# A change to a kernel

A Trainium2 kernel in Tile for eight cores. Each change is traced through the code before it is run; then its result is given, and at the end why.

## The inputs

From the reference program:

~~~python
kernel_name = 'mk_macaron_d1_jaxref_r8_ae5849'
~~~

The reference program's inputs, by name, type and shape, before any split over the cores:

~~~text
L0_attn_x: bfloat16 [1, 2048, 128]
L0_attn_Wqkv: bfloat16 [128, 384]
L0_attn_Wproj: bfloat16 [128, 128]
L0_ffn_Wqkv: bfloat16 [6, 128, 3072]
L0_ffn_q_scale: bfloat16 [6, 64]
L0_ffn_k_scale: bfloat16 [6, 64]
L0_ffn_Wo: bfloat16 [6, 1024, 128]
L0_ffn_ln_g: bfloat16 [6, 128]
L0_ffn_ln_b: bfloat16 [6, 128]
L0_ffn_W1: bfloat16 [6, 128, 682]
L0_ffn_b1: bfloat16 [6, 682]
L0_ffn_W2: bfloat16 [6, 341, 128]
L0_ffn_b2: bfloat16 [6, 128]
~~~

## The kernel

This version passes the check below.

~~~python
import numpy as np
import ml_dtypes
import concourse.bass as bass
import concourse.tile as tile
from concourse import mybir
F32 = mybir.dt.float32
BF = mybir.dt.bfloat16
OP = mybir.AluOpType
AF = mybir.ActivationFunctionType
AX = mybir.AxisListType.X
DEPTH = 6
HALF = 341
NEG = -30000.0
SHARD = ("core_a", "core_b", "hbm")
def input_shard_spec():
    return {
        "L0_attn_x": (None, SHARD, None),
        "L0_ffn_Wo": (None, SHARD, None),
    }
def _constants():
    p = np.arange(128)
    c = {}
    c["ident"] = np.eye(128)
    c["center"] = np.eye(128) - 1.0 / 128
    c["mean"] = np.full((128, 128), 1.0 / 128)
    c["ones"] = np.ones((128, 128))
    c["headsum"] = (p[:, None] // 32 == p[None, :] // 32).astype(float)
    lsel = np.zeros((128, 2, 128))
    for t in range(2):
        for hf in range(2):
            w = t + 2 * hf
            lsel[32 * w : 32 * w + 32, t, 64 * hf : 64 * hf + 64] = 1
    c["lsel"] = lsel.reshape(128, -1)
    c["i32"] = (p[:, None] % 32 == np.arange(32)[None, :]).astype(float)
    t = p % 32
    k = np.arange(64)
    masks = {}
    masks["masks"] = np.where((k[None] >= t[:, None]) & (k[None] <= t[:, None] + 32), 0.0, NEG)
    i = np.arange(32)
    kk = p % 64
    mt = np.where((kk[:, None] >= i[None]) & (kk[:, None] <= i[None] + 32), 0.0, NEG)
    masks["maskt"] = mt
    ls = np.zeros((128, 32))
    ls[:64, :] = 1
    ls[:64, 1] = 0
    ls[64:, 1] = 1
    c["sums"] = ls
    sub = np.zeros((128, 4, 128))
    for j in range(4):
        sub[32 * j, j, :64] = -1
        sub[32 * j + 1, j, 64:] = -1
    c["sub"] = sub.reshape(128, -1)
    offs, cols, n = {}, [], 0
    for key, v in c.items():
        offs[key] = (n, n + v.shape[1])
        n += v.shape[1]
        cols.append(v)
    const = np.concatenate(cols, 1).astype(ml_dtypes.bfloat16)
    percore = np.zeros((8, 128, 1024 + 512))
    half = np.arange(0, 64, 2, dtype=np.float64)
    inv_freq = 1.0 / 10000.0 ** (half / 64)
    base = (half + 0.4 * 64) / (1.4 * 64)
    for r in range(8):
        tt = 256 * r + np.arange(256)
        fr = tt[None, :] * inv_freq[:, None]
        z = base[:, None] ** ((tt[None, :] - 1024) / 16.0)
        four = np.stack([np.cos(fr) * z, np.sin(fr) * z, np.cos(fr) / z, np.sin(fr) / z], 1)
        percore[r, :, :1024] = np.tile(four.reshape(32, 1024), (4, 1))
        full = np.zeros((128, 512))
        for g in range(2):
            for ch in range(2):
                for_s = masks["masks"].copy()
                for_t = masks["maskt"].copy()
                if r == 0 and ch == 0:
                    for_s[:32, :32] = NEG
                full[:, (2 * g + ch) * 64 : (2 * g + ch) * 64 + 64] = for_s
                for t2 in range(2):
                    m = for_t.copy()
                    if r == 0 and ch == 0 and t2 == 0:
                        m[:32] = NEG
                    o = 256 + 128 * t2 + (2 * g + ch) * 32
                    full[:, o : o + 32] = m
        percore[r, :, 1024:1536] = full
    percore = percore.reshape(8 * 128, -1).astype(ml_dtypes.bfloat16)
    y = np.arange(3968) - 1920
    caus = np.where(y[None, :] <= p[:, None], 0.0, NEG)
    xx = np.arange(3968) - 1920
    caust = np.where(p[:, None] <= xx[None, :], 0.0, NEG)
    return const, offs, percore, caus.astype(ml_dtypes.bfloat16), caust.astype(ml_dtypes.bfloat16)
def kernel(tc, ins, outs):
    nc = tc.nc
    const_np, offs, percore_np, caus_np, caust_np = _constants()
    d_const = nc.inline_tensor(const_np)
    d_core = nc.inline_tensor(percore_np)
    d_caus = nc.inline_tensor(caus_np)
    d_caust = nc.inline_tensor(caust_np)
    pid = nc.partition_id()
    x_in = ins["L0_attn_x"]
    Wqkv, Wo = ins["L0_ffn_Wqkv"], ins["L0_ffn_Wo"]
    out = outs[0]
    import contextlib
    with contextlib.ExitStack() as es:
        ec = es.enter_context
        cst = ec(tc.sbuf_pool(name="cst", bufs=1))
        wk = ec(tc.sbuf_pool(name="wk", bufs=2))
        wk3 = ec(tc.sbuf_pool(name="wk3", bufs=4))
        ps = ec(tc.psum_pool(name="ps", bufs=4))
        ps2 = ec(tc.psum_pool(name="ps2", bufs=2))
        ET = mybir.EngineType
        ec(tc.manual_schedule(engines={ET.PE, ET.Activation, ET.DVE, ET.Pool}))
        V, S, G, T = nc.vector, nc.scalar, nc.gpsimd, nc.tensor
        x0n = wk.tile([128, 2, 128], BF, name="x0n", tag="io", bufs=3)
        nc.sync.dma_start(out=x0n[:], in_=x_in.rearrange("o (t p) c -> p (o t) c", p=128))
        const = cst.tile(list(const_np.shape), BF, name="const")
        nc.sync.dma_start(out=const[:], in_=d_const[:, :])
        def C(name, n=None):
            a, b = offs[name]
            v = const[:, a:b]
            return v if n is None else v.rearrange("p (n m) -> p n m", n=n)
        core = cst.tile([128, 1536], BF, name="core")
        nc.sync.dma_start(out=core[:], in_=d_core[bass.ds(pid * 128, 128), :])
        btab = core[:, 0:1024].rearrange("p (n t) -> p n t", n=4)
        mask = core[:, 1024:1536]
        ident = C("ident")
        qrow = cst.tile([12, 64], BF, name="qrow")
        nc.scalar.dma_start(out=qrow[0:6, :], in_=ins["L0_ffn_q_scale"][:, :])
        nc.scalar.dma_start(out=qrow[6:12, :], in_=ins["L0_ffn_k_scale"][:, :])
        lnrow = cst.tile([12, 128], BF, name="lnrow")
        nc.scalar.dma_start(out=lnrow[0:6, :], in_=ins["L0_ffn_ln_g"][:, :])
        nc.scalar.dma_start(out=lnrow[6:12, :], in_=ins["L0_ffn_ln_b"][:, :])
        b2row = cst.tile([DEPTH, 128], BF, name="b2row")
        nc.scalar.dma_start(out=b2row[:], in_=ins["L0_ffn_b2"][:, :])
        b1r = cst.tile([DEPTH, 2, 342], BF, name="b1r")
        nc.gpsimd.memset(b1r[:], 0.0)
        nc.scalar.dma_start(out=b1r[:, :, 0:HALF], in_=ins["L0_ffn_b1"].rearrange("l (n h) -> l n h", n=2))
        wvwo = wk.tile([128, 2176], BF, name="wvwo", tag="wqkraw", bufs=2)
        wv = wvwo[:, 0:768].rearrange("p (l d) -> p l d", l=DEPTH)
        wo = wvwo[:, 768:1536].rearrange("p (l d) -> p l d", l=DEPTH)
        nc.gpsimd.dma_start(out=wv, in_=Wqkv[:, :, bass.ds(pid * 128 + 2048, 128)].rearrange("l c d -> c l d"))
        nc.scalar.dma_start(out=wo, in_=Wo.rearrange("l d c -> d l c"))
        wqk, wqkraw, w1p, w2 = [], [], [], []
        for l in range(DEPTH):
            a = wk.tile([128, 2176], BF, name="wqkraw", bufs=2)
            nc.sync.dma_start(out=a[:, 0:2048], in_=Wqkv[l, :, 0:2048])
            wqkraw.append(a)
            wqk.append(cst.tile([128, 2, 4, 2, 4, 32], BF, name=f"wqk{l}"))
            b = cst.tile([128, 2, 342], BF, name=f"w1p{l}")
            nc.vector.memset(b[:, :, HALF:342], 0.0)
            nc.sync.dma_start(out=b[:, :, 0:HALF], in_=ins["L0_ffn_W1"][l, :, :].rearrange("c (n h) -> c n h", n=2))
            w1p.append(b)
            d = cst.tile([114, 3, 128], BF, name=f"w2_{l}")
            nc.sync.dma_start(out=d[:, 0:2, :], in_=ins["L0_ffn_W2"][l, 0:228, :].rearrange("(j p) c -> p j c", p=114))
            nc.sync.dma_start(out=d[0:113, 2, :], in_=ins["L0_ffn_W2"][l, 228:341, :])
            w2.append(d)
        wattn = cst.tile([128, 384], BF, name="wattn")
        nc.sync.dma_start(out=wattn[:], in_=ins["L0_attn_Wqkv"][:, :])
        wproj = cst.tile([128, 128], BF, name="wproj")
        nc.sync.dma_start(out=wproj[:], in_=ins["L0_attn_Wproj"][:, :])
        eps = cst.tile([128, 1], F32, name="eps")
        G.memset(eps[:], 1e-5)
        tiny = cst.tile([128, 1], F32, name="tiny")
        G.memset(tiny[:], 1e-30)
        ones_bf = C("ones")
        NL = 2 * DEPTH
        rx = [cst.tile([128, 9, 34], BF, name=f"rx{i}") for i in range(DEPTH)] * 2
        rk = [cst.tile([128, 9, 2, 128], BF, name=f"rk{i}") for i in range(DEPTH)] * 2
        rf = [cst.tile([128, 9, 2], BF, name=f"rf{i}") for i in range(DEPTH)] * 2
        for i in range(DEPTH):
            G.memset(rx[i][:, 0, :], 0.0)
            G.memset(rk[i][:, 0, :, :], 0.0)
            G.memset(rf[i][:, 0, :], 0.0)
        wvo = [cst.tile([128, 8, 256], BF, name=f"wvo{l}") for l in range(DEPTH)]
        xg = cst.tile([128, 8, 256], BF, name="xg")
        xgn = cst.tile([128, 8, 2, 128], BF, name="xgn")
        og = cst.tile([128, 8, 2, 128], BF, name="og")
        xs1 = [cst.tile([128, 290], BF, name=f"xs1_{i}") for i in range(2)]
        xs2 = [cst.tile([128, 258], BF, name=f"xs2_{i}") for i in range(2)]
        for i in range(2):
            G.memset(xs1[i][:, 288:290], 0.0)
            G.memset(xs2[i][:, 256:258], 0.0)
        shared = rx[:DEPTH] + rk[:DEPTH] + rf[:DEPTH] + wvo + [xg, xgn, og]
        nsem = 4 * NL + DEPTH + 3
        cc = ec(tc.collective(replica_groups=[list(range(8))], shared_outs=[t[:] for t in shared], sems=nsem))
        sem_iter = iter(cc.sems)
        def bcast(dst_ap, dst_tile, src, pat="R p f -> S p R f"):
            sem = next(sem_iter)
            cc.remote_dma_broadcast_einops(dst_ap, src, remote_sem=sem, repeat=pat)
            cc.wait_inc(sem, 16, acquire=[dst_tile[:]])
        for l in range(DEPTH):
            tp = ps.tile([128, 512], BF, name="tp", tag="sm")
            T.transpose(tp[:, 0:128], wv[:, l, :], ident)
            wvt = wk.tile([128, 128], BF, name="wvt")
            V.tensor_copy(wvt[:], tp[:, 0:128])
            mine = wk.tile([128, 2, 128], BF, name="wvo_mine", bufs=3)
            for h in range(2):
                pv = ps.tile([128, 512], F32, name="pv", tag="sm")
                T.matmul(pv[:, 0:128], lhsT=wvt[64 * h : 64 * h + 64, :], rhs=wo[64 * h : 64 * h + 64, l, :], start=True, stop=True)
                V.tensor_copy(mine[:, h, :], pv[:, 0:128])
            bcast(wvo[l][:], wvo[l], mine[:].rearrange("p h c -> p (h c)"))
        tabs = [cst.tile([128, 8, 256], BF, name=f"tab{l}") for l in range(DEPTH)]
        tq = ps.tile([128, 512], BF, name="tq", tag="sm")
        T.transpose(tq[0:64, 0:12], qrow[:], ident[0:12, 0:12])
        T.transpose(tq[:, 16:28], lnrow[:], ident[0:12, 0:12])
        qst = cst.tile([64, 12], BF, name="qst")
        V.tensor_copy(qst[:], tq[0:64, 0:12])
        lnc = cst.tile([128, 12], F32, name="lnc")
        V.tensor_copy(lnc[:], tq[:, 16:28])
        lnbm = cst.tile([128, DEPTH, DEPTH], BF, name="lnbm")
        G.memset(lnbm[:], 0.0)
        for l in range(DEPTH):
            V.tensor_copy(lnbm[:, l, l : l + 1], tq[:, 22 + l : 23 + l])
        qrep = ps.tile([128, 512], F32, name="qrep", tag="sm")
        sel4 = cst.tile([64, 2, 4, 32], BF, name="sel4")
        for p_ in range(2):
            V.tensor_copy(
                sel4[:, p_, :, :],
                ident[0:64, 32 * p_ : 32 * p_ + 32].unsqueeze(1).broadcast_to([64, 4, 32]),
            )
            T.matmul(qrep[:, 12 * p_ : 12 * p_ + 12], lhsT=sel4[:, p_, :, :].rearrange("k r f -> k (r f)"), rhs=qst[:], start=True, stop=True)
        qsc = cst.tile([128, 2, 12], F32, name="qsc")
        V.tensor_copy(qsc[:].rearrange("p a b -> p (a b)"), qrep[:, 0:24])
        def prep_layer(l):
            e = V if l == 0 else G
            t = tabs[l]
            raw = wqkraw[l][:, 0:2048].rearrange("c (q g r p f) -> c q g r p f", q=2, g=4, r=4, p=2)
            for qk in range(2):
                for p_ in range(2):
                    e.tensor_copy(wqk[l][:, qk, :, p_, :, :], raw[:, qk, :, :, p_, :])
            for qk in range(2):
                for p_ in range(2):
                    sc = qsc[:, p_, 6 * qk + l : 6 * qk + l + 1]
                    for j in range(2):
                        f = (8.0 if qk == 0 else 1.0) * (-1.0 if j == 1 and p_ == 1 else 1.0)
                        e.tensor_scalar(t[:, 4 * j + 2 * qk + p_, :], btab[:, 2 * qk + j, :], sc, f, OP.mult, OP.mult)
        def prep_bias():
            bp = ps2.tile([128, 2, 512], F32, name="bp", tag="ss")
            for l in range(DEPTH):
                for n in range(2):
                    T.matmul(bp[0:DEPTH, n, 0:342], lhsT=lnbm[:, l, :], rhs=w1p[l][:, n, :], start=(l == 0), stop=(l == DEPTH - 1))
            V.tensor_tensor(b1r[:], bp[0:DEPTH, :, 0:342], b1r[:], OP.add)
        def prep_mid():
            wt = ps.tile([128, 512], BF, name="wt", tag="sm")
            for j in range(3):
                T.transpose(wt[:, 128 * j : 128 * j + 128], wattn[:, 128 * j : 128 * j + 128], ident)
            wts = cst.tile([128, 384], BF, name="wts")
            V.tensor_copy(wts[:], wt[:, 0:384])
            gp = ps.tile([128, 512], F32, name="gp", tag="sm")
            T.matmul(gp[:, 0:128], lhsT=wts[:, 0:128], rhs=wts[:, 128:256], start=True, stop=True)
            T.matmul(gp[:, 128:256], lhsT=wts[:, 256:384], rhs=wproj[:], start=True, stop=True)
            gq = cst.tile([128, 128], BF, name="gq")
            wvp = cst.tile([128, 128], BF, name="wvp")
            V.tensor_scalar(gq[:], gp[:, 0:128], 128.0**-0.5, None, OP.mult)
            V.tensor_copy(wvp[:], gp[:, 128:256])
            return gq, wvp
        def onehot(l):
            return ident[0:DEPTH, l : l + 1].broadcast_to([DEPTH, 128])
        def layernorm(src_bf, dst, n=128, gain=None):
            xc = ps.tile([128, 512], F32, name="xc", tag="sm")
            T.matmul(xc[:, 0:n], lhsT=C("center"), rhs=src_bf, start=True, stop=True)
            sq = wk.tile([128, 128], BF, name="lnsq")
            S.activation(sq[:, 0:n], xc[:, 0:n], AF.Square)
            T.matmul(xc[:, 256 : 256 + n], lhsT=C("mean"), rhs=sq[:, 0:n], start=True, stop=True)
            lnv = wk.tile([128, 128], F32, name="lnv")
            S.activation(lnv[:, 0:n], xc[:, 256 : 256 + n], AF.Ln, bias=eps[:, 0:1])
            rstd = wk.tile([128, 128], F32, name="rstd")
            S.activation(rstd[:, 0:n], lnv[:, 0:n], AF.Exp, scale=-0.5)
            if gain is None:
                V.tensor_tensor(dst, xc[:, 0:n], rstd[:, 0:n], OP.mult)
            else:
                V.scalar_tensor_tensor(dst, xc[:, 0:n], gain, rstd[:, 0:n], OP.mult, OP.mult)
        def write_shift(dst, x, off, c):
            o = off + 128 * c
            V.tensor_copy(dst[0:64, o : o + 128], x[0:64, :])
            S.activation(dst[64:128, o + 1 : o + 129], x[64:128, :], AF.Copy)
        x_stack = [cst.tile([128, 128], F32, name=f"xst{c}") for c in range(2)]
        x_res = [cst.tile([128, 128], F32, name=f"xrs{c}") for c in range(2)]
        S.preload_act_table_set("natural_log_exp_and_others")
        def attention(i, l, xs, prep):
            bcast(rx[i][:, 1:9, 0:33], rx[i], xs[:, 256:289])
            tab = tabs[l]
            W = wqk[l]
            xsn = wk.tile([128, 2, 2, 128], BF, name="xsn")
            qkt, ysbs = {}, {}
            def halo_x():
                V.tensor_copy(xs[64:128, 32:33], rx[i][64:128, bass.ds(pid, 1), 32:33].rearrange("p a t -> p (a t)"))
                V.tensor_copy(xs[:, 0:32], rx[i][:, bass.ds(pid, 1), 0:32].rearrange("p a t -> p (a t)"))
            def values():
                for c in (1, 0):
                    xt = ps.tile([128, 512], BF, name="xt", tag="sm")
                    for t in range(2):
                        T.transpose(xt[:, 128 * t : 128 * t + 128], xs[:, 128 * c + 32 * t : 128 * c + 32 * t + 128], ident)
                    S.activation(xsn[:, c, :, :].rearrange("p t f -> p (t f)"), xt[:, 0:256], AF.Copy)
            sbs, rbss, sss, pns = {}, {}, {}, {}
            def project(g):
                sb = wk.tile([128, 2, 2, 256], BF, name="sb", bufs=3)
                sbs[g] = sb
                for qk in range(2):
                    pq = ps.tile([128, 512], F32, name="pq", tag="sm")
                    for c in (1, 0):
                        for p_ in range(2):
                            o = p_ * 256 + 128 * c
                            T.matmul(
                                pq[:, o : o + 128], lhsT=W[:, qk, g, p_, :, :].rearrange("c r f -> c (r f)"),
                                rhs=xs[:, 32 + 128 * c : 160 + 128 * c], start=True, stop=True,
                            )
                    S.activation(sb[:, qk, :, :].rearrange("p a t -> p (a t)"), pq[:], AF.Copy)
            def norms(g):
                sb = sbs[g]
                sq = wk.tile([128, 2, 2, 256], BF, name="sq", tag="t", bufs=5)
                V.tensor_tensor(sq[:], sb[:], sb[:], OP.mult)
                n2 = ps.tile([128, 2, 256], F32, name="n2", tag="sm")
                for p_ in range(2):
                    T.matmul(n2[:], lhsT=C("headsum"), rhs=sq[:, :, p_, :], start=(p_ == 0), stop=(p_ == 1))
                ln2 = wk.tile([128, 2, 256], F32, name="ln2", bufs=1)
                S.activation(ln2[:], n2[:], AF.Ln, bias=tiny[:, 0:1])
                rbs = wk.tile([128, 2, 256], BF, name="rbs")
                rbss[g] = rbs
                S.activation(rbs[:], ln2[:], AF.Exp, scale=-0.5)
            def rotate(g):
                u = g // 2
                if g % 2 == 0:
                    qkt[u] = wk.tile([128, 2, 2, 2, 288], BF, name="qkt")
                sb, rbs = sbs[g], rbss[g]
                V.tensor_scalar(rbs[:], rbs[:], 1e12, None, OP.min)
                qn = wk.tile([128, 2, 2, 256], BF, name="qn", tag="t", bufs=5)
                V.tensor_tensor(qn[:], sb[:], rbs[:].unsqueeze(2).broadcast_to([128, 2, 2, 256]), OP.mult)
                us = []
                for j in range(2):
                    u_ = wk.tile([128, 2, 2, 256], BF, name=f"u{j}", tag="t", bufs=5)
                    V.tensor_tensor(u_[:].rearrange("p q a t -> p (q a t)"), qn[:].rearrange("p q a t -> p (q a t)"), tab[:, 4 * j : 4 * j + 4, :].rearrange("p n t -> p (n t)"), OP.mult)
                    us.append(u_)
                V.tensor_tensor(qkt[u][:, g % 2, :, :, 32:288], us[0][:], us[1][:, :, ::-1, :], OP.add)
                if g % 2 == 1:
                    ksend = wk.tile([128, 128], BF, name="ksend")
                    G.tensor_copy(ksend[:].rearrange("p (g a t) -> p g a t", g=2, a=2), qkt[u][:, :, 1, :, 256:288])
                    bcast(rk[i][:, 1:9, u, :], rk[i], ksend[:])
            def halo_k(u):
                G.tensor_copy(
                    qkt[u][:, :, 1, :, 0:32],
                    rk[i][:, bass.ds(pid, 1), u, :].rearrange("p o (g a t) -> p (o g) a t", g=2, a=2),
                )
            def scores(u, rr):
                ss = ps2.tile([128, 2, 512], F32, name="ss")
                sss[u, rr] = ss
                for b in range(2):
                    T.matmul(ss[:, b, :], lhsT=ident, rhs=mask, start=True, stop=False, skip_group_check=True)
                inner = [(c, w) for c in (1, 0) for w in (3, 2, 1, 0) if (c, w) != (0, 0)]
                for kind, wins in ((0, inner), (1, inner), (0, [(0, 0)]), (1, [(0, 0)])):
                    for c, w in wins:
                        for g in range(2):
                            for a in range(2):
                                for b in range(2):
                                    r = 2 * rr + b
                                    rows = slice(32 * r, 32 * r + 32)
                                    t0 = 128 * c + 32 * w
                                    q_ = qkt[u][rows, g, 0, a, 32 + t0 : 64 + t0]
                                    k_ = qkt[u][rows, g, 1, a, t0 : t0 + 64]
                                    t, hf = w % 2, w // 2
                                    if kind == 0:
                                        o = 64 * (2 * g + c)
                                        T.matmul(
                                            ss[32 * w : 32 * w + 32, b, o : o + 64], lhsT=q_, rhs=k_,
                                            start=False, stop=False, tile_position=(32 * r, 32 * w), skip_group_check=True,
                                        )
                                    else:
                                        o = 256 + 128 * t + 32 * (2 * g + c)
                                        T.matmul(
                                            ss[64 * hf : 64 * hf + 64, b, o : o + 32], lhsT=k_, rhs=q_,
                                            start=False, stop=False, tile_position=(32 * r, 64 * hf), skip_group_check=True,
                                        )
            pes = {}
            def rowmax(u, rr):
                ss = sss[u, rr]
                nm = wk.tile([128, 8], BF, name="nm")
                V.tensor_reduce(nm[:].rearrange("p (b n) -> p b n", b=2), ss[:, :, 0:256].rearrange("p b (n k) -> p b n k", n=4), AX, OP.max, negate=True)
                dm = wk.tile([128, 8, 32], BF, name="dm")
                G.tensor_tensor(dm[:], C("i32").unsqueeze(1).broadcast_to([128, 8, 32]), nm[:].unsqueeze(2).broadcast_to([128, 8, 32]), OP.mult)
                for b in range(2):
                    for t in range(2):
                        o = 256 + 128 * t
                        T.matmul(ss[:, b, o : o + 128], lhsT=C("lsel", 2)[:, t, :], rhs=dm[:, 4 * b : 4 * b + 4, :].rearrange("p n i -> p (n i)"), start=False, stop=False, skip_group_check=True)
                pe = wk.tile([128, 2, 256], BF, name="pe")
                pes[u, rr] = pe
                S.activation(pe[:], ss[:, :, 256:512], AF.Exp)
            def normalize(u, rr):
                ss, pe = sss[u, rr], pes[u, rr]
                lp = ps.tile([128, 512], F32, name="lp", tag="sm")
                for j in range(4):
                    b, t = j // 2, j % 2
                    T.matmul(lp[32 * j : 32 * j + 32, 0:128], lhsT=C("sums"), rhs=pe[:, b, 128 * t : 128 * t + 128], start=True, stop=True, tile_position=(0, 32 * j))
                lnl = wk.tile([128, 128], BF, name="lnl")
                S.activation(lnl[:], lp[:, 0:128], AF.Ln)
                for j in range(4):
                    b, t = j // 2, j % 2
                    o = 256 + 128 * t
                    T.matmul(ss[:, b, o : o + 128], lhsT=C("sub", 4)[:, j, :], rhs=lnl[:], start=False, stop=True, skip_group_check=True)
                pn = wk.tile([128, 2, 2, 2, 2, 32], BF, name="pn")
                pns[u, rr] = pn
                S.activation(pn[:].rearrange("p b t g c n -> p b (t g c n)"), ss[:, :, 256:512], AF.Exp)
            def weigh(u, rr):
                pn = pns[u, rr]
                ysb = wk3.tile([128, 2, 512], BF, name="ysb")
                ysbs[u, rr] = ysb
                for hf in range(2):
                    y = ps.tile([128, 512], F32, name="y", tag="sm")
                    for c in range(2):
                        for t in range(2):
                            o = (2 * c + t) * 128
                            T.matmul(
                                y[:, o : o + 128].rearrange("p (b g n) -> p b g n", b=2, g=2),
                                lhsT=xsn[64 * hf : 64 * hf + 64, c, t, :],
                                rhs=pn[64 * hf : 64 * hf + 64, :, t, :, c, :],
                                start=True, stop=True,
                            )
                    (S.copy if hf == 0 else V.tensor_copy)(ysb[:, hf, :], y[:])
            def finish():
                po = ps.tile([128, 512], F32, name="po", tag="sm")
                k_ = 0
                for u in range(2):
                    for rr in range(2):
                        for b in range(2):
                            for g in range(2):
                                h = 4 * (2 * u + g) + 2 * rr + b
                                o = b * 64 + g * 32
                                T.matmul(
                                    po[:, 0:256].rearrange("p (w i) -> p w i", w=8),
                                    lhsT=wvo[l][:, h // 2, 128 * (h % 2) : 128 * (h % 2) + 128],
                                    rhs=ysbs[u, rr][:].rearrange("p f (ct k i) -> p (f ct) k i", ct=4, k=4)[:, :, 2 * b + g, :],
                                    start=(k_ == 0), stop=(k_ == 15),
                                )
                                k_ += 1
                pov = po[:, 0:256].rearrange("p (f c n) -> p f c n", f=2, c=2)
                for c in (1, 0):
                    xv = x_stack[c][:].rearrange("p (f n) -> p f n", f=2)
                    V.tensor_tensor(xv, pov[:, :, c, :], xv, OP.add)
                    write_shift(xs2[i % 2], x_stack[c], 0, c)
                    if c == 1:
                        bcast(rf[i][:, 1:9, 0:1], rf[i], xs2[i % 2][:, 256:257])
            halo_x()
            project(0)
            project(1)
            values()
            norms(0)
            norms(1)
            project(2)
            if prep is not None:
                prep()
            rotate(0)
            norms(2)
            project(3)
            rotate(1)
            norms(3)
            halo_k(0)
            scores(0, 0)
            rotate(2)
            scores(0, 1)
            rowmax(0, 0)
            normalize(0, 0)
            rotate(3)
            rowmax(0, 1)
            weigh(0, 0)
            normalize(0, 1)
            halo_k(1)
            scores(1, 0)
            weigh(0, 1)
            rowmax(1, 0)
            scores(1, 1)
            normalize(1, 0)
            rowmax(1, 1)
            weigh(1, 0)
            normalize(1, 1)
            weigh(1, 1)
            finish()
        def ffn(i, l, last):
            xs = xs2[i % 2]
            gate, xns, hps = {}, {}, {}
            for c in (1, 0):
                hps[c] = ps2.tile([128, 2, 512], F32, name="hp", tag="ss")
                for n in (1, 0):
                    for j in range(3):
                        T.matmul(hps[c][0:114, n, 128 * j : 128 * j + 128], lhsT=b1r[:, n, 114 * j : 114 * j + 114], rhs=onehot(l), start=(j == 0), stop=False, skip_group_check=True)
            for c in (1, 0):
                if c == 0:
                    V.tensor_copy(xs[64:128, 0:1], rf[i][64:128, bass.ds(pid, 1), 0:1].rearrange("p a t -> p (a t)"))
                xn = wk.tile([128, 128], BF, name="xn")
                layernorm(xs[:, 128 * c : 128 * c + 128], xn[:], gain=lnc[:, l : l + 1])
                xns[c] = xn
            for c in (1, 0):
                for n in (1, 0):
                    for j in range(3):
                        T.matmul(hps[c][0:114, n, 128 * j : 128 * j + 128], lhsT=w1p[l][:, n, 114 * j : 114 * j + 114], rhs=xns[c][:], start=False, stop=True, skip_group_check=True)
            for c in (1, 0):
                gate[c] = wk.tile([114, 384], BF, name="gl")
            for c in (1, 0):
                S.activation(gate[c][:], hps[c][0:114, 1, 0:384], AF.Gelu)
            S.preload_act_table_set("natural_log_exp_and_others")
            for c in (1, 0):
                hh = wk.tile([114, 3, 128], BF, name="hh")
                V.tensor_tensor(hh[:].rearrange("p j t -> p (j t)"), hps[c][0:114, 0, 0:384], gate[c][:], OP.mult)
                po = ps.tile([128, 512], F32, name="pf", tag="sm")
                for j in range(3):
                    n = 114 if j < 2 else 113
                    T.matmul(po[:, 0:128], lhsT=w2[l][0:n, j, :], rhs=hh[0:n, j, :], start=(j == 0), stop=False)
                T.matmul(po[:, 0:128], lhsT=b2row[:], rhs=onehot(l), start=False, stop=True)
                V.tensor_tensor(x_stack[c][:], po[:, 0:128], x_stack[c][:], OP.add)
                if not last:
                    write_shift(xs1[(i + 1) % 2], x_stack[c], 32, c)
        def ln_plain(dst, c):
            xb = wk.tile([128, 128], BF, name="xb")
            G.tensor_copy(xb[:], x_res[c][:])
            layernorm(xb[:], dst)
        def stack(s):
            for c in (1, 0):
                ln_plain(x_stack[c][:], c)
                write_shift(xs1[(s * DEPTH) % 2], x_stack[c], 32, c)
            for l in range(DEPTH):
                i = s * DEPTH + l
                prep = (lambda: prep_layer(l + 1)) if s == 0 and l + 1 < DEPTH else None
                attention(i, l, xs1[i % 2], prep)
                ffn(i, l, l == DEPTH - 1)
            for c in (1, 0):
                V.scalar_tensor_tensor(x_res[c][:], x_stack[c][:], 0.5, x_res[c][:], OP.mult, OP.add)
        xt0 = ps.tile([128, 512], BF, name="xt0", tag="sm")
        for c in range(2):
            T.transpose(xt0[:, 128 * c : 128 * c + 128], x0n[:, c, :], ident)
        for c in (1, 0):
            V.tensor_copy(x_res[c][:], xt0[:, 128 * c : 128 * c + 128])
        prep_layer(0)
        prep_bias()
        stack(0)
        caus = wk.tile([128, 2176], BF, name="caus", tag="wqkraw", bufs=2)
        caust = wk.tile([128, 2176], BF, name="caust", tag="wqkraw", bufs=2)
        nc.sync.dma_start(out=caus[:], in_=d_caus[:, bass.ds(1792 - pid * 256, 2176)])
        nc.sync.dma_start(out=caust[:], in_=d_caust[:, bass.ds(pid * 256, 2176)])
        gq, wvp = prep_mid()
        xh = wk.tile([128, 256], BF, name="xh", tag="io", bufs=3)
        for c in (1, 0):
            ln_plain(xh[:, 128 * c : 128 * c + 128], c)
        bcast(xg[:], xg, xh[:])
        tp = ps.tile([128, 512], BF, name="tpm", tag="sm")
        for c in range(2):
            T.transpose(tp[:, 128 * c : 128 * c + 128], xh[:, 128 * c : 128 * c + 128], ident)
        xhn = wk.tile([128, 256], BF, name="xhn", tag="io", bufs=3)
        V.tensor_copy(xhn[:], tp[:, 0:256])
        bcast(xgn[:].rearrange("p r a b -> p r (a b)"), xgn, xhn[:])
        qp = ps.tile([128, 512], F32, name="qp", tag="sm")
        T.matmul(qp[:, 0:256], lhsT=gq[:], rhs=xh[:], start=True, stop=True)
        qm = wk.tile([128, 256], BF, name="qm", tag="io", bufs=3)
        V.tensor_copy(qm[:], qp[:, 0:256])
        xgf = xg[:].rearrange("p r t -> p (r t)")
        dms = []
        for t in range(2):
            mx = wk.tile([128, 2], F32, name="mx")
            for j in range(2):
                sp = ps2.tile([128, 2, 512], F32, name="sp", tag="ss")
                for b in range(2):
                    k0 = 512 * (2 * j + b)
                    T.matmul(sp[:, b, :], lhsT=ident, rhs=caus[:, k0 + 128 - 128 * t : k0 + 640 - 128 * t], start=True, stop=False)
                    T.matmul(sp[:, b, :], lhsT=qm[:, 128 * t : 128 * t + 128], rhs=xgf[:, k0 : k0 + 512], start=False, stop=True)
                V.tensor_reduce(mx[:, j : j + 1], sp[:].rearrange("p b k -> p (b k)"), AX, OP.max)
            nmx = wk.tile([128, 1], F32, name="nmx")
            V.tensor_reduce(nmx[:], mx[:], AX, OP.max, negate=True)
            dm = wk.tile([128, 128], BF, name="dmm")
            V.tensor_scalar(dm[:], ident, nmx[:, 0:1], None, OP.mult)
            dms.append(dm)
        acc = ps.tile([128, 512], F32, name="acc", tag="sm")
        lacc = ps.tile([128, 512], F32, name="lacc", tag="sm")
        for kq in range(4):
            st = ps2.tile([128, 2, 512], F32, name="st", tag="ss")
            for j in range(4):
                kt = 4 * kq + j
                dst = st[:, j // 2, 256 * (j % 2) : 256 * (j % 2) + 256]
                o = 1920 - 128 * kt
                T.matmul(dst, lhsT=ident, rhs=caust[:, o : o + 256], start=True, stop=False, skip_group_check=True)
                T.matmul(dst, lhsT=xgf[:, 128 * kt : 128 * kt + 128], rhs=qm[:], start=False, stop=False, skip_group_check=True)
                for t in range(2):
                    T.matmul(dst[:, 128 * t : 128 * t + 128], lhsT=ones_bf, rhs=dms[t][:], start=False, stop=True, skip_group_check=True)
            pm = wk3.tile([128, 4, 256], BF, name="pm", tag="ysb")
            S.activation(pm[:].rearrange("p k q -> p (k q)"), st[:].rearrange("p b q -> p (b q)"), AF.Exp)
            for j in range(4):
                kt = 4 * kq + j
                T.matmul(acc[:, 0:256], lhsT=xgn[:, kt // 2, kt % 2, :], rhs=pm[:, j, :], start=(kt == 0), stop=(kt == 15))
                T.matmul(lacc[:, 0:256], lhsT=ones_bf, rhs=pm[:, j, :], start=(kt == 0), stop=(kt == 15))
        lnrl = wk.tile([128, 2, 256], F32, name="lnrl", tag="ln2", bufs=1)
        S.activation(lnrl[:, 0, :], lacc[:, 0:256], AF.Ln)
        S.activation(lnrl[:, 1, :], lnrl[:, 0, :], AF.Exp, scale=-1.0)
        ym = wk.tile([128, 256], BF, name="ym", tag="io", bufs=3)
        V.tensor_tensor(ym[:], acc[:, 0:256], lnrl[:, 1, :], OP.mult)
        om = ps.tile([128, 512], F32, name="om", tag="sm")
        T.matmul(om[:, 0:256], lhsT=wvp[:], rhs=ym[:], start=True, stop=True)
        for c in (1, 0):
            V.tensor_tensor(x_res[c][:], om[:, 128 * c : 128 * c + 128], x_res[c][:], OP.add)
        stack(1)
        xo = wk.tile([128, 256], BF, name="xo", tag="io", bufs=3)
        for c in (1, 0):
            V.tensor_copy(xo[:, 128 * c : 128 * c + 128], x_res[c][:])
        to = ps.tile([128, 512], BF, name="to", tag="sm")
        for c in range(2):
            T.transpose(to[:, 128 * c : 128 * c + 128], xo[:, 128 * c : 128 * c + 128], ident)
        xon = wk.tile([128, 256], BF, name="xon", tag="io", bufs=3)
        V.tensor_copy(xon[:], to[:, 0:256])
        bcast(og[:].rearrange("p r a b -> p r (a b)"), og, xon[:])
        nc.sync.dma_start(
            out=out.rearrange("o (r t p) c -> p (o r t) c", r=8, p=128),
            in_=og[:].rearrange("p r t c -> p (r t) c"),
        )
~~~

## The check

Each version is built for the chip and then run in the instruction-level simulator with its race detector on. The run must end, and the outputs must be finite and agree with the reference within bounds. A version can fail by a data race, a semaphore race, a deadlock, NaN or inf, wrong values, a read of memory that it has not written, or a refusal by the build. The simulator fills memory that was never written with NaN and refuses most reads of bytes that still belong to an earlier tile. Tile gives a tile its slot at its first write; tiles of one tag take their slots in the order in which the code first writes them, while other ready work may be reordered; a deadlock over slots is found when the kernel is built.

## Change 1, to the kernel above

~~~diff
--- before.py
+++ after.py
@@ -169,7 +169,7 @@
             G.memset(rx[i][:, 0, :], 0.0)
             G.memset(rk[i][:, 0, :, :], 0.0)
             G.memset(rf[i][:, 0, :], 0.0)
-        wvo = [cst.tile([128, 8, 256], BF, name=f"wvo{l}") for l in range(DEPTH)]
+        wvo = cst.tile([128, 8, DEPTH, 2, 128], BF, name="wvo")
         xg = cst.tile([128, 8, 256], BF, name="xg")
         xgn = cst.tile([128, 8, 2, 128], BF, name="xgn")
         og = cst.tile([128, 8, 2, 128], BF, name="og")
@@ -178,47 +178,53 @@
         for i in range(2):
             G.memset(xs1[i][:, 288:290], 0.0)
             G.memset(xs2[i][:, 256:258], 0.0)
-        shared = rx[:DEPTH] + rk[:DEPTH] + rf[:DEPTH] + wvo + [xg, xgn, og]
-        nsem = 4 * NL + DEPTH + 3
+        shared = rx[:DEPTH] + rk[:DEPTH] + rf[:DEPTH] + [wvo, xg, xgn, og]
+        nsem = 4 * NL + 4
         cc = ec(tc.collective(replica_groups=[list(range(8))], shared_outs=[t[:] for t in shared], sems=nsem))
         sem_iter = iter(cc.sems)
         def bcast(dst_ap, dst_tile, src, pat="R p f -> S p R f"):
             sem = next(sem_iter)
             cc.remote_dma_broadcast_einops(dst_ap, src, remote_sem=sem, repeat=pat)
             cc.wait_inc(sem, 16, acquire=[dst_tile[:]])
-        for l in range(DEPTH):
-            tp = ps.tile([128, 512], BF, name="tp", tag="sm")
-            T.transpose(tp[:, 0:128], wv[:, l, :], ident)
-            wvt = wk.tile([128, 128], BF, name="wvt")
-            V.tensor_copy(wvt[:], tp[:, 0:128])
-            mine = wk.tile([128, 2, 128], BF, name="wvo_mine", bufs=3)
-            for h in range(2):
-                pv = ps.tile([128, 512], F32, name="pv", tag="sm")
-                T.matmul(pv[:, 0:128], lhsT=wvt[64 * h : 64 * h + 64, :], rhs=wo[64 * h : 64 * h + 64, l, :], start=True, stop=True)
-                V.tensor_copy(mine[:, h, :], pv[:, 0:128])
-            bcast(wvo[l][:], wvo[l], mine[:].rearrange("p h c -> p (h c)"))
+        def prep_values():
+            mine = wk.tile([128, DEPTH, 2, 128], BF, name="wvo_mine", tag="mine", bufs=1)
+            wvt = wk.tile([128, DEPTH, 128], BF, name="wvt", tag="mine2", bufs=1)
+            for q in range(2):
+                tp = ps.tile([128, 512], BF, name="tp", tag="sm")
+                for l in range(3):
+                    T.transpose(tp[:, 128 * l : 128 * l + 128], wv[:, 3 * q + l, :], ident)
+                V.tensor_copy(wvt[:, 3 * q : 3 * q + 3, :].rearrange("p l d -> p (l d)"), tp[:, 0:384])
+            for q in range(2):
+                pv = ps2.tile([128, 2, 512], F32, name="pv", tag="ss")
+                for l in range(3):
+                    for h in range(2):
+                        T.matmul(pv[:, h, 128 * l : 128 * l + 128], lhsT=wvt[64 * h : 64 * h + 64, 3 * q + l, :], rhs=wo[64 * h : 64 * h + 64, 3 * q + l, :], start=True, stop=True, skip_group_check=True)
+                for h in range(2):
+                    S.activation(mine[:, 3 * q : 3 * q + 3, h, :], pv[:, h, 0:384].rearrange("p (l c) -> p l c", l=3), AF.Copy)
+            bcast(wvo[:].rearrange("p r l h c -> p r (l h c)"), wvo, mine[:].rearrange("p l h c -> p (l h c)"))
         tabs = [cst.tile([128, 8, 256], BF, name=f"tab{l}") for l in range(DEPTH)]
-        tq = ps.tile([128, 512], BF, name="tq", tag="sm")
-        T.transpose(tq[0:64, 0:12], qrow[:], ident[0:12, 0:12])
-        T.transpose(tq[:, 16:28], lnrow[:], ident[0:12, 0:12])
-        qst = cst.tile([64, 12], BF, name="qst")
-        V.tensor_copy(qst[:], tq[0:64, 0:12])
         lnc = cst.tile([128, 12], F32, name="lnc")
-        V.tensor_copy(lnc[:], tq[:, 16:28])
         lnbm = cst.tile([128, DEPTH, DEPTH], BF, name="lnbm")
-        G.memset(lnbm[:], 0.0)
-        for l in range(DEPTH):
-            V.tensor_copy(lnbm[:, l, l : l + 1], tq[:, 22 + l : 23 + l])
-        qrep = ps.tile([128, 512], F32, name="qrep", tag="sm")
-        sel4 = cst.tile([64, 2, 4, 32], BF, name="sel4")
-        for p_ in range(2):
-            V.tensor_copy(
-                sel4[:, p_, :, :],
-                ident[0:64, 32 * p_ : 32 * p_ + 32].unsqueeze(1).broadcast_to([64, 4, 32]),
-            )
-            T.matmul(qrep[:, 12 * p_ : 12 * p_ + 12], lhsT=sel4[:, p_, :, :].rearrange("k r f -> k (r f)"), rhs=qst[:], start=True, stop=True)
         qsc = cst.tile([128, 2, 12], F32, name="qsc")
-        V.tensor_copy(qsc[:].rearrange("p a b -> p (a b)"), qrep[:, 0:24])
+        def prep_small():
+            tq = ps.tile([128, 512], BF, name="tq", tag="sm")
+            T.transpose(tq[0:64, 0:12], qrow[:], ident[0:12, 0:12])
+            T.transpose(tq[:, 16:28], lnrow[:], ident[0:12, 0:12])
+            qst = cst.tile([64, 12], BF, name="qst")
+            V.tensor_copy(qst[:], tq[0:64, 0:12])
+            V.tensor_copy(lnc[:], tq[:, 16:28])
+            G.memset(lnbm[:], 0.0)
+            for l in range(DEPTH):
+                V.tensor_copy(lnbm[:, l, l : l + 1], tq[:, 22 + l : 23 + l])
+            qrep = ps.tile([128, 512], F32, name="qrep", tag="sm")
+            sel4 = cst.tile([64, 2, 4, 32], BF, name="sel4")
+            for p_ in range(2):
+                V.tensor_copy(
+                    sel4[:, p_, :, :],
+                    ident[0:64, 32 * p_ : 32 * p_ + 32].unsqueeze(1).broadcast_to([64, 4, 32]),
+                )
+                T.matmul(qrep[:, 12 * p_ : 12 * p_ + 12], lhsT=sel4[:, p_, :, :].rearrange("k r f -> k (r f)"), rhs=qst[:], start=True, stop=True)
+            V.tensor_copy(qsc[:].rearrange("p a b -> p (a b)"), qrep[:, 0:24])
         def prep_layer(l):
             e = V if l == 0 else G
             t = tabs[l]
@@ -254,6 +260,8 @@
             return gq, wvp
         def onehot(l):
             return ident[0:DEPTH, l : l + 1].broadcast_to([DEPTH, 128])
+        def warm(dst):
+            T.matmul(dst, lhsT=ident, rhs=mask, start=True, stop=True, skip_group_check=True)
         def layernorm(src_bf, dst, n=128, gain=None):
             xc = ps.tile([128, 512], F32, name="xc", tag="sm")
             T.matmul(xc[:, 0:n], lhsT=C("center"), rhs=src_bf, start=True, stop=True)
@@ -275,8 +283,9 @@
         x_stack = [cst.tile([128, 128], F32, name=f"xst{c}") for c in range(2)]
         x_res = [cst.tile([128, 128], F32, name=f"xrs{c}") for c in range(2)]
         S.preload_act_table_set("natural_log_exp_and_others")
+        def send_x(i):
+            bcast(rx[i][:, 1:9, 0:33], rx[i], xs1[i % 2][:, 256:289])
         def attention(i, l, xs, prep):
-            bcast(rx[i][:, 1:9, 0:33], rx[i], xs[:, 256:289])
             tab = tabs[l]
             W = wqk[l]
             xsn = wk.tile([128, 2, 2, 128], BF, name="xsn")
@@ -296,6 +305,7 @@
                 sbs[g] = sb
                 for qk in range(2):
                     pq = ps.tile([128, 512], F32, name="pq", tag="sm")
+                    warm(pq[:])
                     for c in (1, 0):
                         for p_ in range(2):
                             o = p_ * 256 + 128 * c
@@ -343,6 +353,7 @@
                 ss = ps2.tile([128, 2, 512], F32, name="ss")
                 sss[u, rr] = ss
                 for b in range(2):
+                    warm(ss[:, b, :])
                     T.matmul(ss[:, b, :], lhsT=ident, rhs=mask, start=True, stop=False, skip_group_check=True)
                 inner = [(c, w) for c in (1, 0) for w in (3, 2, 1, 0) if (c, w) != (0, 0)]
                 for kind, wins in ((0, inner), (1, inner), (0, [(0, 0)]), (1, [(0, 0)])):
@@ -415,6 +426,8 @@
                     (S.copy if hf == 0 else V.tensor_copy)(ysb[:, hf, :], y[:])
             def finish():
                 po = ps.tile([128, 512], F32, name="po", tag="sm")
+                for _ in range(3):
+                    warm(po[:])
                 k_ = 0
                 for u in range(2):
                     for rr in range(2):
@@ -424,7 +437,7 @@
                                 o = b * 64 + g * 32
                                 T.matmul(
                                     po[:, 0:256].rearrange("p (w i) -> p w i", w=8),
-                                    lhsT=wvo[l][:, h // 2, 128 * (h % 2) : 128 * (h % 2) + 128],
+                                    lhsT=wvo[:, h // 2, l, h % 2, :],
                                     rhs=ysbs[u, rr][:].rearrange("p f (ct k i) -> p (f ct) k i", ct=4, k=4)[:, :, 2 * b + g, :],
                                     start=(k_ == 0), stop=(k_ == 15),
                                 )
@@ -439,12 +452,11 @@
             halo_x()
             project(0)
             project(1)
-            values()
             norms(0)
             norms(1)
+            values()
             project(2)
-            if prep is not None:
-                prep()
+            prep()
             rotate(0)
             norms(2)
             project(3)
@@ -458,13 +470,13 @@
             normalize(0, 0)
             rotate(3)
             rowmax(0, 1)
+            halo_k(1)
+            scores(1, 0)
             weigh(0, 0)
             normalize(0, 1)
-            halo_k(1)
-            scores(1, 0)
+            scores(1, 1)
+            rowmax(1, 0)
             weigh(0, 1)
-            rowmax(1, 0)
-            scores(1, 1)
             normalize(1, 0)
             rowmax(1, 1)
             weigh(1, 0)
@@ -477,6 +489,8 @@
             for c in (1, 0):
                 hps[c] = ps2.tile([128, 2, 512], F32, name="hp", tag="ss")
                 for n in (1, 0):
+                    warm(hps[c][:, n, :])
+                    warm(hps[c][:, n, :])
                     for j in range(3):
                         T.matmul(hps[c][0:114, n, 128 * j : 128 * j + 128], lhsT=b1r[:, n, 114 * j : 114 * j + 114], rhs=onehot(l), start=(j == 0), stop=False, skip_group_check=True)
             for c in (1, 0):
@@ -494,17 +508,22 @@
             for c in (1, 0):
                 S.activation(gate[c][:], hps[c][0:114, 1, 0:384], AF.Gelu)
             S.preload_act_table_set("natural_log_exp_and_others")
-            for c in (1, 0):
-                hh = wk.tile([114, 3, 128], BF, name="hh")
-                V.tensor_tensor(hh[:].rearrange("p j t -> p (j t)"), hps[c][0:114, 0, 0:384], gate[c][:], OP.mult)
+            hhs, pos = {}, {}
+            for c in (1, 0):
+                hhs[c] = wk.tile([114, 3, 128], BF, name="hh")
+                V.tensor_tensor(hhs[c][:].rearrange("p j t -> p (j t)"), hps[c][0:114, 0, 0:384], gate[c][:], OP.mult)
                 po = ps.tile([128, 512], F32, name="pf", tag="sm")
+                pos[c] = po
+                T.matmul(po[:, 0:128], lhsT=b2row[:], rhs=onehot(l), start=True, stop=False)
                 for j in range(3):
                     n = 114 if j < 2 else 113
-                    T.matmul(po[:, 0:128], lhsT=w2[l][0:n, j, :], rhs=hh[0:n, j, :], start=(j == 0), stop=False)
-                T.matmul(po[:, 0:128], lhsT=b2row[:], rhs=onehot(l), start=False, stop=True)
-                V.tensor_tensor(x_stack[c][:], po[:, 0:128], x_stack[c][:], OP.add)
+                    T.matmul(po[:, 0:128], lhsT=w2[l][0:n, j, :], rhs=hhs[c][0:n, j, :], start=False, stop=(j == 2))
+            for c in (1, 0):
+                V.tensor_tensor(x_stack[c][:], pos[c][:, 0:128], x_stack[c][:], OP.add)
                 if not last:
                     write_shift(xs1[(i + 1) % 2], x_stack[c], 32, c)
+                    if c == 1:
+                        send_x(i + 1)
         def ln_plain(dst, c):
             xb = wk.tile([128, 128], BF, name="xb")
             G.tensor_copy(xb[:], x_res[c][:])
@@ -513,9 +532,19 @@
             for c in (1, 0):
                 ln_plain(x_stack[c][:], c)
                 write_shift(xs1[(s * DEPTH) % 2], x_stack[c], 32, c)
+                if c == 1:
+                    send_x(s * DEPTH)
+            if s == 0:
+                prep_small()
+                prep_layer(0)
             for l in range(DEPTH):
                 i = s * DEPTH + l
-                prep = (lambda: prep_layer(l + 1)) if s == 0 and l + 1 < DEPTH else None
+                def prep():
+                    if s == 0 and l == 0:
+                        prep_values()
+                        prep_bias()
+                    if s == 0 and l + 1 < DEPTH:
+                        prep_layer(l + 1)
                 attention(i, l, xs1[i % 2], prep)
                 ffn(i, l, l == DEPTH - 1)
             for c in (1, 0):
@@ -525,8 +554,6 @@
             T.transpose(xt0[:, 128 * c : 128 * c + 128], x0n[:, c, :], ident)
         for c in (1, 0):
             V.tensor_copy(x_res[c][:], xt0[:, 128 * c : 128 * c + 128])
-        prep_layer(0)
-        prep_bias()
         stack(0)
         caus = wk.tile([128, 2176], BF, name="caus", tag="wqkraw", bufs=2)
         caust = wk.tile([128, 2176], BF, name="caust", tag="wqkraw", bufs=2)
~~~

### Trace

1. Hunks in order.
 - `wvo` becomes one `[128, 8, DEPTH, 2, 128]` tile.
 - `shared` and `nsem` change (now `4 * NL + 4`).
 - The per-layer value loop becomes `prep_values`, with `mine` and `wvt` at `bufs=1` and `pv` on tag "ss".
 - The small-constant work becomes `prep_small`.
 - `warm` adds matmuls into `pq`, `ss`, `po` and `hp`.
 - `send_x` moves the rx broadcast to just after `write_shift` for c=1.
 - `finish` indexes the new `wvo`.
 - `values`, `weigh`, `halo_k` and `scores` are reordered.
 - In `ffn`, b2 goes first and two `pf` tiles are held.
 - `stack` calls `prep_small` and `prep_layer(0)`; `prep` becomes a nested def.

2. Semaphores. `send_x(s * DEPTH)` gives i=0 and 6. The ffn calls `send_x(i + 1)` only when not last, which gives 1..5 and 7..11: 12 in total. rk takes 2 per layer (24), rf takes 12, and wvo, xg, xgn and og take 4. That is 52, and `4 * 12 + 4` = 52, so every `next(sem_iter)` has its own entry.

3. `wvo` layout. The source flattens as (l h c), the destination as "p r (l h c)". `finish` reads `wvo[:, h // 2, l, h % 2, :]`. For l=0, h=0 this is rank 0, half 0; for l=5, h=15 it is rank 7, half 1. `mine[:, 3 * q : 3 * q + 3, h, :]` is filled for q=0 (layers 0..2) and q=1 (3..5), h=0 and 1, so all 1536 columns are written before the send. The values agree with the old indexing.

4. `prep_values` on the engines. `tp` holds three 128-column transposes. In `pv`, h=0 uses rows 0..63 and bank 0 while h=1 uses rows 64..127 and bank 1. The Trainium skill's PSUM page warns that different row tiles must not write one bank at the same time; here each bank has one row tile. Each product is one matmul, so a later `start=True` clearing bits in the bank harms no sum. ScalarE reads PSUM and writes bf16 to SBUF, which is legal.

5. Does `send_x` read its columns too early? `write_shift(..., 32, 1)` writes 160:288 on the lower half and 161:289 on the upper half; column 288 of the lower half comes from the memset. The send reads 256:289, all written. The later c=0 writes cover 32:161, and `halo_x` writes 0:33, so neither overlaps the source. rx[6] is rx[0], and `send_x(6)` follows the middle attention, which waited for xg from every core after its layer 5. No overwrite of an unread halo is found.

6. Do moved setup values arrive before use? `prep_small` writes `qsc`, `lnc` and `lnbm`; then `prep_layer(0)` reads `qsc`, and `prep_bias` reads `lnbm` inside attention 0. `ffn` reads `b1r` afterwards. `wvo` is sent in attention 0 before its `finish`. `prep` reads `l` and `s` while the loop stands at that trip.

7. Slots of "wqkraw" (2). wvwo takes one, raw0 the other; raw1 needs one of them released, and raw0 is released first, by `prep_layer(0)`. `prep_layer(1)` reads raw1 just after `prep_values`, so the release precedes the need. `prep_bias` needs `w1p[5]`, which uses no such slot; its load can be issued as ready work, since SP is not in `manual_schedule`.

8. Reordered attention with two `ss` slots. `scores(1, 0)` needs `ss(0,0)`, whose last reader is in `normalize(0, 0)`, earlier. `scores(1, 1)` needs `ss(0,1)`, last read in `normalize(0, 1)`, also earlier. `pn` number 3 in `normalize(1, 0)` needs `weigh(0, 0)`, and number 4 needs `weigh(0, 1)`; both come before. `pe` number 3 in `rowmax(1, 0)` follows `normalize(0, 0)`. No cycle here.

9. `warm` and `ffn`. Each warm has `start=True, stop=True` and is followed by a `start=True` in the same bank. In `hp`, the K=6 bias with j=0 clears the bits over all four quadrants (114 rounds to 128), and j=1,2 overwrite clear bits. `pf` starts with b2 and ends at j=2. The two `pf` tiles fit in four "sm" banks; `ps` 4 plus `ps2` 2x2 is all 8 banks.

10. SBUF space. The old wk tiles were `wvt` 2x256 and `wvo_mine` 3x512, or 2048 bytes. The new are `mine` 3072 and `wvt` 1536, or 4608: growth of 2560. The total must be formed.
 - cst: const 2944, core 3072, qrow 128, lnrow 256, b2row 256, b1r 1368, wqk 24576, w1p 8208, w2 4608, wattn 768, wproj 256, eps and tiny 8: 46448.
 - rx 3672, rk 27648, rf 216, wvo 24576, xg, xgn and og 12288: 114848.
 - xs1 and xs2 2192, tabs 24576, qst, lnc, lnbm, sel4 and qsc 752, x_stack and x_res 2048, wts, gq and wvp 1280: 145696.

11. wk without the changed tiles:
 - io 1536, wqkraw 8704, lnsq, lnv and rstd 2560, xsn 2048, sb 6144, t 10240, ln2 2048, rbs 2048: 35328.
 - qkt 9216, ksend 512, nm 32, dm 1024, pe 2048, lnl 512, pn 2048, xn 512, gl and hh 3072, xb 512, mx, nmx and dmm 536: 55352.
 - wk3: ysb 8192.
 
 Before: 145696 + 55352 + 2048 + 8192 = 211288. After: 213848. The Trainium skill's SBUF page gives about 208 KiB usable per partition after the DMA scratch, which is 212992. The old total fits with 1704 to spare; the new one is over by 856, before any padding.

12. Can a slot escape that sum? `mine` and `wvt` have their own tags "mine" and "mine2", so they share no slot with a dead tile, and the pools all stay open in one ExitStack. Moving `qst` and `sel4` into a function leaves them in `cst`. Nothing else shrinks.

13. Weighing. Dataflow, semaphores, PSUM banks and slot order all close. The only fault found is the space sum, which would hold on every schedule and be met at the build. Its uncertainty is that the limit is stated as approximate. The forecast is a build refusal for lack of SBUF.

Verdict before the run: the build refuses it (chance of passing: 27 in 100).

### Result

The version was refused by the build.

~~~text
ValueError: Not enough space for pool "wk3" with 8 kb per partition, max_allocated=0 in MemoryType.SB. There was 6.28125 kb per partition left
Pool allocated at kernel.py:118
~~~

## Trying a fix

Step 11 found this fault: pool "wk3" needs 8 kb, its four ysb tiles, and 6.28125 kb is left, a shortfall of 1760 bytes. The 3072 bytes of `mine` must share an existing slot; two 4608-byte "qkt" slots are idle until `rotate(0)`.

~~~diff
--- before.py
+++ after.py
@@ -188,5 +188,5 @@
             cc.wait_inc(sem, 16, acquire=[dst_tile[:]])
         def prep_values():
-            mine = wk.tile([128, DEPTH, 2, 128], BF, name="wvo_mine", tag="mine", bufs=1)
+            mine = wk.tile([128, DEPTH, 2, 128], BF, name="wvo_mine", tag="qkt")
             wvt = wk.tile([128, DEPTH, 128], BF, name="wvt", tag="mine2", bufs=1)
             for q in range(2):
~~~

Sharing "qkt" frees 3072 bytes, so "wk3" should fit with 1312 to spare. `mine` precedes the first qkt tile; the second, first written in `rotate(2)`, may wait for the `wvo` send to finish reading `mine`. That send depends only on earlier work, so no slot cycle appears. The remaining risk is a hidden race or build fault in the moved sends and setup, since the build stopped before either could show. Chance of passing: 80 in 100.

The patched version passed the check.

The pass confirms that a shared slot closes the shortage and that the send of `mine` from a "qkt" slot raises no slot deadlock at the build and no race in the simulator; the patched version was not run on a chip. The patch cures the fault and keeps the single `wvo` send. The "must" before the run was too strong: any other saving of at least 1760 bytes per partition would also have met the space sum. It gives up one overlap: in the first attention, the second qkt tile may wait for that send. `wvt` keeps its own 1536 bytes.

## Why change 1 failed

Pools open at the same time must fit together in each partition, and a tag costs its slot count times its largest tile, live or idle. The build applies this rule, and the SBUF page's figure of about 208 KiB agrees. Before the change the smaller `wvt` and `wvo_mine` kept the sum legal with 800 bytes left over; the larger tiles that replaced them, still on tags of their own in `wk`, grew it by 2560.

On a chip. The build refuses this version, so no program exists and nothing reaches a chip.

The trace in hindsight. The forecast was right. Steps 10 and 11 decided it, by the real cause: the growth of 2560 recounts, and so do the listed sizes.

Step 11's margins are false. "fits with 1704 to spare" is 800 by the message, and "over by 856" is 1760. Both miss 904 bytes. Rounding every slot up to 32 bytes would add 744 (608 in `cst`, 136 in `wk`); the other 160 is not explained by the printed lines. The step did say "before any padding": leaving it out understated the overrun, which does not change the forecast, but it also overstated the old kernel's spare.

The refusal settles step 13's doubt about the approximate limit. It left the semaphore, slot-order and PSUM steps untested; the patched version, which differs only in the slot of `mine`, passed and bears out their finding of no fault in the check.

To carry over. When a change enlarges a tag's largest tile, raises its slot count or adds a tag in a nearly full SBUF, as merging per-layer temporaries into one tile can, add up all pools in bytes with slots padded, and see whether an existing tag's slots could hold them.
